# A change to a kernel

A Trainium2 kernel in raw Bass. Each change is traced through the code before it is run; then its result is given, and at the end why.

## The inputs

From the reference program:

~~~python
kernel_name = 'mk_flamingo_gated_d2_seqx_r4_36c070'
~~~

The reference program's inputs, by name, type and shape:

~~~text
x: float32 [8, 256, 512]
ctx_2048: float32 [8, 256, 512]
g_xattn: float32 [2]
g_ffn: float32 [2]
L0_ffn_w_gate_up: float32 [4096, 512]
L0_ffn_w_proj: float32 [512, 2048]
L1_xattn_q_w: float32 [512, 512]
L1_xattn_q_b: float32 [512]
L1_xattn_k_w: float32 [512, 512]
L1_xattn_k_b: float32 [512]
L1_xattn_v_w: float32 [512, 512]
L1_xattn_v_b: float32 [512]
L1_xattn_k_img_w: float32 [512, 512]
L1_xattn_k_img_b: float32 [512]
L1_xattn_v_img_w: float32 [512, 512]
L1_xattn_v_img_b: float32 [512]
L1_xattn_o_w: float32 [512, 512]
L1_xattn_o_b: float32 [512]
L1_xattn_norm_q_w: float32 [512]
L1_xattn_norm_k_w: float32 [512]
L1_xattn_norm_k_img_w: float32 [512]
L1_ffn_w_norm: float32 [512]
L1_ffn_w_gv: float32 [4096, 512]
L1_ffn_w_out: float32 [512, 2048]
~~~

## The kernel

This version passes the check below. Parts that the changes do not touch are left out, as marked.

~~~python
from collections import namedtuple
from contextlib import ExitStack
import concourse.bass as bass
from concourse import mybir
ALU = mybir.AluOpType
ACT = mybir.ActivationFunctionType
F32 = mybir.dt.float32
BF16 = mybir.dt.bfloat16
F16 = mybir.dt.float16
U16T = mybir.dt.uint16
AX_X = mybir.AxisListType.X
P = 128
D = 512
KD = D // P
HID = 2048
KH = HID // P
NB = 8
S = 256
TB = S // P
NT = NB * TB
NH = 16
DH = D // NH
HH = NH // 2
NG = NH // 4
HV = DH + 1
TRI = S + P
SCALE = float(DH) ** -0.5
W_COLS = KD * 2 * HID + KH * D
UP_AT = KD * 2 * HID
W_STEP = W_COLS // NB
UNIT = W_STEP // 3
LN_EPS = 1e-5
MAGIC = 1.5 * 2.0 ** 23
NEG = -1e30
Sems = namedtuple("Sems", """
# ... lines 36 to 42 stand in the diff
    c_ks c_kd c_qs c_qd c_xs c_xd c_row ld_nq
    c_pv c_pvr c_pjq c_qss c_qinv c_qn c_qt c_qtr c_po c_xo c_const c_vb c_vo c_vor c_bias c_xb
    d_st d_line d_hw d_xr d_tq d_q d_sv d_qt d_g d_gu d_sg d_u d_so d_tu d_u16 d_ut d_last d_lasta d_lastv d_y d_res
""".split())
class Own:
    def __init__(self, sem):
        self.sem, self.n = sem, 0
    def up(self):
        self.n += 1
        return self.sem, 1
    def now(self):
        return self.sem, self.n
class Ring:
    def __init__(self, banks, order):
        self.banks, self.order = banks, order
        assert len(order) % len(banks) == 0
        self.index = {o[0]: k for k, o in enumerate(order) if o}
# ... lines 60 to 74 left out
class Places:
    def __init__(self, raised):
        self.raised, self.at, self.last = raised, {}, {}
    def put(self, bank, name, batch):
        sem, n, j, _ = self.raised[name]
        self.at[name, batch] = (bank,) + self.last[bank]
        self.last[bank] = (sem, n * batch + j + 1)
    def turn(self, turn, orders):
        for bank, names in zip((4, 5, 6, 7), orders):
            for name in names.split():
                batch = turn - self.raised[name][3]
                if batch in range(NB) and (name, batch) not in self.at:
                    self.put(bank, name, batch)
def views(arena, plan):
    out, at = {}, 0
    for name, dims, dt in plan:
# ... lines 91 to 95 left out
        v = arena[:, at // 4:at // 4 + (n * size) // 4]
# ... lines 97 to 103 left out
        at += nbytes
    return out, at
def as16(bank, dt):
    return bank.bitcast(dt)
def doubled(v):
    return bass.AP(tensor=v.tensor, offset=v.offset, ap=[v.ap[0], (0, 2), v.ap[1]])
def corners(bank):
    return bank[:, 0:2 * S].rearrange("p (a b) -> p a b", a=2)[:, :, 0:P]
def strip(bank, m):
    return corners(bank)[:, :, m * DH:(m + 1) * DH]
def build(nc, x, ctx, ctxT, gates, w0, w1, wkv, wqo, vec, wnorm, wqk, cols, cst, masks, selq, selc, out):
    with ExitStack() as stack:
# ... lines 116 to 118 left out
        W0 = sb("W0", [P, W_COLS], BF16)
        W1 = sb("W1", [P, W_COLS], BF16)
        ARENA = sb("ARENA", [P, 20416], F32)
        KEEP = [("identf", (P,), F32), ("identb", (P,), BF16), ("ones", (DH,), F32), ("gate", (4,), F32), ("tgate", (4,), F32),
                ("minus_half", (4,), F32), ("abs_sum", (24,), F32), ("scl", (24,), F32), ("wscale", (4,), F32), ("mv", (2, 2), F32),
                ("stats", (2, 6), F32), ("ve", (2,), F32), ("rstd", (2,), F32), ("mean", (2,), F32), ("ss", (3, 8), F32),
                ("sm", (3, 4), F32), ("selc", (4, P), BF16), ("trip", (P,), BF16), ("row", (D,), F32), ("qbias", (D,), BF16), ("cols", (12,), F32),
                ("nqk", (4,), F32), ("mvd", (2, 2), F32), ("statsd", (2, 6), F32), ("rstdd", (2,), F32), ("ri", (2,), F32), ("slope", (2,), F32),
                ("shift", (2,), F32), ("smd", (4, 2), F32), ("sv", (2, 2), F32), ("warm", (2,), F32), ("wmax", (16,), F32), ("hs", (4,), F32), ("yv", (2,), F32), ("yi", (2,), F32), ("um", (2, 4), F32), ("so", (2, 2), F32)]
        keep, kept = views(ARENA, KEEP)
        rest = ARENA[:, (kept + 31) // 32 * 8:]
        def area(a, plan):
            v, used = views(a, plan)
            assert used <= a.free_size() * 4, (used, a.free_size() * 4, plan)
# ... lines 133 to 145 stand in the diff
                            ("neg", (1024,), BF16), ("row", (D,), F32), ("left", (D,), F32)])
        bufB["parts"] = CT.rearrange("p k s -> p (k s)").bitcast(F16).rearrange("p (w n) -> p w n", w=2)
        w0f = W0[:, :].bitcast(F32)
        bufW = area(w0f, [("K", (TB, D), F32), ("KT", (2 * KD, S), F32), ("QT", (2 * KD, S), F32), ("V", (TB, D), F32),
                          ("u", (TB, HID), F32), ("planes", (2 * KD, S), U16T), ("wqk", (D,), F32)])
        bufW.update({n + "16": v for n, v in area(w0f, [("K", (TB, 2 * D), U16T), ("KT", (2 * KD, 2 * S), U16T), ("QT", (2 * KD, 2 * S), U16T)]).items()})
        for n, name in enumerate(("uq16", "uk16")):
            bufW[name] = bufW["u"][:, 0, n * TB * D:(n + 1) * TB * D].bitcast(U16T).rearrange("p (a b) -> p a b", a=TB)
        vbs = bufB["left"].rearrange("p (k c) -> p k c", k=KD)
        bufC = area(below, [("wqo", (2, KD * D), F32), ("F", (TB, D), F32), ("xn", (TB, D), F32), ("PT", (8, 2 * S), F32), ("OT", (KD, S), F32),
                            ("UT", (KH * P,), BF16), ("U16", (HID,), BF16), ("q16", (TB, D), BF16), ("QQ", (TB, D), BF16), ("SG", (2, D), F32),
                            ("h", (TB, D), F32), ("K0", (TB, D), F32), ("sq", (D,), BF16), ("NM", (TB, NH), F32)])
        bufC.update(area(bufC["K0"].rearrange("p a b -> p (a b)"), [("wn", (D,), F32), ("rec", (S,), F32), ("MT", (S,), BF16),
                                                                          ("MHL", (TB, P), BF16)]))
        bufC.update({n + "16": v for n, v in area(below, [("wqo", (2, KD * D), F32), ("F", (TB, 2 * D), U16T), ("xn", (TB, 2 * D), U16T)]).items()})
        CT16 = CT.rearrange("p k s -> p (k s)").bitcast(U16T).rearrange("p (k s) -> p k s", k=KD)
        diag = scrA["raw0"][:, 0, 0:P]
        bank = stack.enter_context(nc.psum_tensor("bank", [P, 8, 512], F32))
        banks = [bank[:, n, :] for n in range(8)]
# ... lines 165 to 168 left out
        def scores_of(first):
            return [(f"sc{g}", s.a_scr, 4, g, late) for g in (first, first + 1)]
        def probs_of(j, first):
            return [(f"pr{g}", s.a_ex, 16, 4 * g + by_bank.index(j), late) for g in (first, first + 1)]
        kv = [[(f"kv{i}", s.a_kvr, 4, i, late * (i // 2))] for i in range(4)]
        gs = [("gs0", s.a_s, 3, 0, 0), ("gs1", s.a_s, 3, 1, late), ("gs2", s.a_s, 3, 2, late)]
        ringA = [Ring([banks[0]], scores_of(0) + [("mt0", s.a_mtr, 2, 0, late)] + scores_of(2) + [("mt1", s.a_mtr, 2, 1, late)]),
                 Ring([banks[1]], scores_of(0) + [("ot2", s.a_otr, 3, 0, 2)] + kv[0] + scores_of(2) + kv[1]),
                 Ring([banks[2]], scores_of(0) + gs[1:3] + scores_of(2) + gs[0:1]),
                 Ring([banks[3]], scores_of(0) + gs[1:3] + scores_of(2) + gs[0:1]),
                 Ring([banks[4]], [("pv1", s.a_pvr, 2, 1, 2)] + probs_of(0, 0) + [("pv0", s.a_pvr, 2, 0, late)] + probs_of(0, 2)),
                 Ring([banks[5]], [("sum1", s.a_sumr, 2, 1, 2)] + probs_of(1, 0) + [("sum0", s.a_sumr, 2, 0, late)] + probs_of(1, 2)),
                 Ring([banks[6]], kv[2] + probs_of(2, 0) + [("ot0", s.a_otr, 3, 1, 2), ("xt0", s.a_xtr, 2, 0, 0)] + probs_of(2, 2)),
                 Ring([banks[7]], kv[3] + probs_of(3, 0) + [("ot1", s.a_otr, 3, 2, 2), ("xt1", s.a_xtr, 2, 1, 0)] + probs_of(3, 2))]
        def staged(b, i):
            return bufA["tmp"][:, i, :] if 4 * b + i < TB else bufA["kv"][:, i % 2, :]
# ... lines 185 to 189 left out
        for g in range(NG):
# ... lines 191 to 198 left out
        places.last = {4: (s.a_pvr, 2 * NB), 5: (s.a_otr, 3 * NB - 2), 6: (s.b_xy, 2 * NB - 1), 7: (s.b_xy, 2 * NB),
# ... lines 200 to 215 left out
        for turn in range(3, NB):
# ... lines 217 to 224 left out
        for k, (name, batch) in enumerate(ends):
            places.put((0, 1, 2, 3, 4, 6, 7, 5)[k % 8], name, batch)
        def bank_c(name, batch):
            n, sem, value = places.at[name, batch]
# ... lines 229 to 241 left out
        for t in range(TB):
            UT[NB - 1, t] = bufC["PT"][:, 2 * t:2 * t + 2, :].rearrange("p a b -> p (a b)").bitcast(BF16)
        UT[NB - 2, 1] = bufC["PT"][:, 5:7, :].rearrange("p a b -> p (a b)").bitcast(BF16)
        U16 = {(d, t): bufC["U16"] for d in range(NB) for t in range(TB)}
        U16[NB - 2, 1] = U16[NB - 1, 1] = bufC["F"].rearrange("p a b -> p (a b)").bitcast(BF16)
        QQ[NB - 1] = bufC["PT"][:, 4, :].bitcast(BF16).rearrange("p (t d) -> p t d", t=TB)
# ... lines 248 to 255 left out
        def half(n):
# ... lines 257 to 259 left out
        def sync_program(sp):
# ... lines 261 to 265 left out
            def load_keys(f):
                if f < NB:
                    sp.wait_ge(s.a_st, max(0, 16 * (f - 1)))
                    sp.dma_start(bufA["KT"][:, f % 2 * KD:(f % 2 + 1) * KD, :], ctxT[:, f * KD * S:(f + 1) * KD * S]
                                 ).then_inc((s.ld_kt0, s.ld_kt1)[f % 2], 16)
            def load_values(f):
                if f < NB:
                    sp.wait_ge(s.a_pv, max(0, 2 * (f - 1)))
                    sp.dma_start(bufA["RV"][:, f % 2 * TB:(f % 2 + 1) * TB, :], ctx[f * TB:(f + 1) * TB, :, :].rearrange("t p d -> p t d")
# ... lines 275 to 292 left out
            sp.dma_start(bufA["wkv"][:, 0, 0:2 * D], wkv[:, 0:2 * D]).then_inc(s.ld_wk, 16)
            sp.dma_start(keep["row"], vec[:, 0:D]).then_inc(s.ld_kb, 16)
            sp.dma_start(bufA["wkv"][:, 0, 2 * D:KD * D], wkv[:, 2 * D:KD * D]).then_inc(s.ld_wk2, 16)
            load_x(0)
            sp.dma_start(pre["cst"], cst).then_inc(s.ld_cst, 16)
# ... lines 298 to 300 left out
            sp.dma_start(bufA["wkv"][:, 1, :], wkv[:, KD * D:2 * KD * D]).then_inc(s.ld_wv, 16)
            sp.dma_start(pre["masks"], masks).then_inc(s.ld_sel, 16)
            sp.dma_start(pre["selq"], selq).then_inc(s.ld_sel, 16)
            sp.dma_start(pre["selc"], selc).then_inc(s.ld_sel, 16)
# ... lines 305 to 345 left out
            sp.wait_ge(s.a_ot, 3 * NB)
# ... lines 347 to 364 left out
            def turn_planes(src, done):
                sp.dma_start_transpose(bufW["planes"].rearrange("p a b -> p (a b)").rearrange("p (n s) -> p n s", s=P),
                                       src.rearrange("p a b -> p (a b)")).then_inc(done, 16)
# ... lines 368 to 396 left out
            def store_out(d, t):
                done = (s.st_out0, s.st_out1)[t]
                sp.wait_ge(s.d_res, TB * d + t + 1)
                sp.wait_ge(done, 16 * d)
                sp.dma_start(out[d * TB + t, :, :], xt_of(d, t)).then_inc(done, 16)
            def store_halves(d, t):
                sp.wait_ge(s.st_out1, 16 * d)
                for n in range(2):
                    sp.wait_ge(s.d_res, TB * d + t + n + 1)
                    sp.dma_start(out[d * TB + t, :, half(n)], xt_of(d, t)[:, half(n)]).then_inc(s.st_out1, 16)
# ... lines 407 to 447 left out
            store_out(c, 0)
            store_out(c, 1)
            store_out(b, 0)
            store_halves(b, 1)
            sp.wait_ge(s.st_out0, 16 * NB)
            sp.wait_ge(s.st_out1, 16 * NB + 16)
        def tensor_program(pe):
            def turned(to, tiles, one):
                for k, tile in enumerate(tiles):
                    mm = pe.transpose(to[:, k * P:(k + 1) * P], tile, one)
# ... lines 458 to 468 stand in the diff
                pe.wait_ge((s.ld_kt0, s.ld_kt1)[b % 2], 16 * (b // 2 + 1))
                if (b, g) == (0, 0):
                    pe.wait_ge(s.const, 3)
                if (b, g) == (NB - 1, 2):
# ... lines 473 to 479 stand in the diff
                                       start=False, stop=(t == 1), skip_group_check=True)
                mm.then_inc(s.a_sc, 1)
            def a_max_turn(turn, b, half):
                pe.wait_ge(*ringA[0].freed(f"mt{half}", turn))
                pe.wait_ge(s.a_mhl, 2 * b + half + 1)
                bank = as16(banks[0], BF16)
                for t in range(TB):
                    mm = pe.transpose(bank[:, t * P:(t + 1) * P], bufA["MHL"][:, 2 * half + t, :], keep["identb"])
                mm.then_inc(s.a_mt, 1)
            def a_probs(b, g):
                QT, KT = (bufA[n][:, b % 2 * KD + g, :] for n in ("QT", "KT"))
                SEL, MT = bufA["selq"][:, g % 2, :], bufA["MTA"][:, g // 2, :]
                pe.wait_ge(s.a_mtr, 2 * b + g // 2 + 1)
                if (b, g) == (0, 0):
                    pe.wait_ge(s.a_kvr, 2)
                if (b, g) == (NB - 1, 0):
                    pe.wait_ge(s.b_xl, 2)
# ... lines 497 to 513 stand in the diff
                RV = bufA["RV"][:, b % 2 * TB:(b % 2 + 1) * TB, :]
# ... lines 515 to 521 stand in the diff
                        for j in range(4):
                            c = (2 * half + n) * P + j * DH
                            mm = pe.matmul(part(pv, j)[:, n * S + q0:(n + 1) * S], RV[:, kb, c:c + DH], bufA["PT"][:, 4 * n + j, at:at + S - q0],
                                           start=(kb == 0), stop=(kb == 1), skip_group_check=True)
# ... lines 526 to 532 stand in the diff
                        at, q0 = kb * S, kb * P
                        for j in range(4):
                            mm = pe.matmul(part(total, j)[:, q0:S], bufA["count"][:, n, :], bufA["PT"][:, 4 * n + j, at:at + S - q0],
                                           start=(kb == 0 and n == 0), stop=(kb == 1 and n == 1), skip_group_check=True)
                mm.then_inc(s.a_sum, 1)
            def a_turn_sums(turn, b):
                if b < NB - 1:
                    pe.wait_ge(*ringA[1].freed("ot2", turn))
                pe.wait_ge(s.a_sumr, 2 * b + 2)
                turned(banks[1 if b < NB - 1 else 5], [scrA["SS"][:, half, t * P:(t + 1) * P] for half in range(2) for t in range(TB)],
                       keep["identf"]).then_inc(s.a_ot, 1)
            def a_turn_out(turn, b):
                pe.wait_ge(s.a_pvr, 2 * b + 2)
                for t in range(TB):
                    pe.wait_ge(*ringA[6 + t].freed(f"ot{t}", turn))
                    turned(banks[6 + t], [bufA["OT"][:, g, t * P:(t + 1) * P] for g in range(NG)], keep["identf"]).then_inc(s.a_ot, 1)
            def a_turn_x(turn, f):
                for t in range(TB):
                    pe.wait_ge(*ringA[6 + t].freed(f"xt{t}", turn))
                    pe.wait_ge(s.a_xn, 2 * f + t + 1)
                    turned(banks[6 + t], [bufA["xn"][:, t, k * P:(k + 1) * P] for k in range(KD)], keep["identf"]).then_inc(s.a_xt, 1)
            def a_project(turn, b, i, ks=range(KD)):
                what, t = i // TB, i % TB
                at = bank_of_kv(b, i)
                bank = banks[at]
                W = bufA["wkv"][:, what, :].rearrange("p (k d) -> p k d", k=KD)
                pe.wait_ge((s.ld_wk, s.ld_wv)[what], 16)
                pe.wait_ge((s.ld_kt0, s.ld_kt1)[b % 2], 16 * (b // 2 + 1))
                if at != 5 and ks[0] == 0:
                    pe.wait_ge(*ringA[at].freed("kv0" if (b, i) == (NB - 1, 3) else f"kv{i}", turn))
                for k in ks:
                    if not what and k == 2:
                        pe.wait_ge(s.ld_wk2, 16)
                    mm = pe.matmul(bank, bufA["KT"][:, b % 2 * KD + k, t * P:(t + 1) * P], W[:, k, :], start=(k == 0), stop=(k == KD - 1))
                if ks[-1] == KD - 1:
                    mm.then_inc(s.a_kv, 1)
            def a_group_sum(turn, b, u):
                n, first = 3 * b + u, 2
                pe.wait_ge(s.a_ab, n + 1)
                for half in range(2):
                    pe.wait_ge(*ringA[first + half].freed(f"gs{u}", turn))
                    mm = pe.matmul(banks[first + half], bufA["block"], scrA["a"][:, n % 4, half * D:(half + 1) * D], start=True, stop=True)
                mm.then_inc(s.a_gs, 1)
            def b_turn_first():
                for t in range(TB):
                    to = banks[6 + t]
                    pe.wait_ge(*((s.a_ex, 16 * (NB - 2) + 14) if t else (s.a_kvr, 4 * NB - 1)))
                    pe.wait_ge(s.b_xn, t + 1)
                    turned(to, [bufB["xn"][:, t, k * P:(k + 1) * P] for k in range(KD)], keep["identf"]).then_inc(s.b_xt, 1)
            def b_gate_up(b, p, parts=(0, 1), sides=(0, 1)):
# ... lines 583 to 585 left out
                if q == 0:
                    pe.wait_ge(s.a_r, 16)
                    pe.wait_ge(s.a_scr, 4 * NB)
# ... lines 589 to 592 left out
                for part_ in parts:
                    bank, col, done = banks[first + part_], part_ * HID + 2 * p * P, (s.b_g, s.b_gu)[part_]
                    for i in sides:
                        for k in range(KD):
                            at = k * 2 * HID + col + i * P
                            pe.matmul(bank[:, i * S:(i + 1) * S], W0[:, at:at + P], xt_half(b, 0)[:, k, :], start=(k == 0), stop=False)
                            mm = pe.matmul(bank[:, i * S:(i + 1) * S], W0[:, at:at + P], xt_half(b, 1)[:, k, :], start=False, stop=(k == KD - 1))
                    if i:
                        mm.then_inc(done, 1)
            def m_weights():
                pe.wait_ge(s.m_in, 1)
                pe.wait_ge(s.a_abs, 3 * NB)
                pe.wait_ge(s.a_mtr, 2 * NB)
                for j in range(4):
                    pe.matmul(part(banks[0], j)[:, 0:P], keep["ones"], diag, start=True, stop=True, skip_group_check=True)
                for j in range(4):
                    mm = pe.matmul(part(banks[0], j)[:, P:P + 24], keep["ones"], keep["abs_sum"], start=True, stop=True, skip_group_check=True)
                mm.then_inc(s.m_tot, 1)
            pe.wait_ge(s.const, 1)
            for n in range(10):
                pe.matmul(banks[7], bufA["MHL"][:, 0, :], bufA["MHL"].rearrange("p a b -> p (a b)"), start=True, stop=True)
# ... lines 614 to 618 left out
            for turn in range(1, NB + 1):
# ... lines 620 to 634 left out
                if end:
                    a_sum(turn, e, 1)
# ... lines 637 to 654 left out
                a_sum(turn, b, 0)
# ... lines 656 to 671 left out
            def b_project(b, p):
# ... lines 673 to 676 left out
                for t in range(TB):
                    if p == 0:
                        pe.wait_ge(*((s.b_xy, 2 * b - 1 + t) if b else (s.a_otr, 3 * NB - 1 + t)))
                    for i in range(2):
                        m = 2 * p + i
                        for what in range(2):
                            mm = pe.matmul(banks[6 + t], hx(q, what)[:, i * S + t * P:i * S + (t + 1) * P], W0[:, UP_AT + m * D:UP_AT + (m + 1) * D],
# ... lines 684 to 692 left out
            WQ = {o: bufC["wqo"][:, n, :].rearrange("p (k d) -> p k d", k=KD) for n, o in enumerate("qo")}
# ... lines 694 to 721 left out
            def c_turn(name, f, src, made, n, done):
                for k in range(2):
# ... lines 724 to 726 left out
                    turned(to, [src[:, t, c * P:(c + 1) * P] for c in (2 * k, 2 * k + 1) for t in range(TB)], keep["identf"]).then_inc(done, 1)
# ... lines 728 to 738 left out
            def c_scores(b, g):
                QT, KT = (bufW[n][:, b % 2 * KD + g, :] for n in ("QT", "KT"))
# ... lines 741 to 746 left out
                for t in range(TB):
                    for j in range(4):
                        mm = pe.matmul(banks[j][:, t * S:(t + 1) * S], part(QT, j)[:, t * P:(t + 1) * P], part(KT, j),
                                       start=(t == 0), stop=(t == 1), skip_group_check=True)
# ... lines 751 to 758 left out
            def c_probs(b, g):
                QT, KT = (bufW[n][:, b % 2 * KD + g, :] for n in ("QT", "KT"))
                pe.wait_ge(s.c_mtr, b + 1)
                pe.wait_ge(s.c_scr, 4 * b + 4)
                for kb in range(TB):
                    for j in range(4):
                        pe.wait_ge(s.c_ex, 8 * b + max(0, 2 * (g - 1) + j // 2 + 1))
                        pe.matmul(banks[j][:, kb * S:(kb + 1) * S], part(KT, j)[:, kb * P:(kb + 1) * P], part(QT, j),
                                  start=(kb == 0), stop=False, skip_group_check=True)
                for kb in range(TB):
                    for j in range(4):
                        mm = pe.matmul(banks[j][:, kb * S:(kb + 1) * S], part(keep["selc"], j)[:, g, :], part(bufC["MT"], j),
                                       start=False, stop=True, skip_group_check=True)
                        if kb == 1:
                            mm.then_inc(s.c_st, 1)
            def c_weigh(b, g):
# ... lines 775 to 778 left out
                for what in range(2):
                    for kb in range(TB):
                        for j in range(4):
                            h = 4 * g + j
                            lhs = keep["ones"] if what else bufW["V"][:, kb, h * DH:(h + 1) * DH]
                            mm = pe.matmul(part(to, j)[:, what * S:(what + 1) * S], lhs, bufC["PT"][:, h % 8, kb * S:(kb + 1) * S],
                                           start=(kb == 0), stop=True, skip_group_check=True)
                mm.then_inc(s.c_pv, 1)
            def d_value_gate(d, j):
                t, n = j // 4, j % 4
                pe.wait_ge(s.d_qt, 16 * (d + 1))
                for name, col, done in ((f"g{j}", HID + n * D, s.d_g), (f"v{j}", n * D, s.d_gu)):
                    to, sem, value = bank_c(name, d)
                    pe.wait_ge(sem, value)
                    for k in range(KD):
                        at = k * 2 * HID + col
                        mm = pe.matmul(to, QQ[d][:, t, k * P:(k + 1) * P], W1[:, at:at + D],
                                       start=(k == 0), stop=(k == KD - 1))
                    mm.then_inc(done, 1)
            def d_turn_last(d, t):
                for n, name in enumerate(("ua", "uv")):
# ... lines 800 to 814 left out
            def d_last_product(d, t):
                pe.wait_ge(s.d_lasta, 1)
                for n, name in enumerate((f"y{t}", "z")):
                    to, sem, value = bank_c(name, d)
                    pe.wait_ge(sem, value)
                    for k in range(KH):
# ... lines 821 to 823 left out
                        mm = pe.matmul(to[:, half(n)], UT[d, t][:, k * P:(k + 1) * P], w[:, half(n)], start=(k == 0), stop=(k == KH - 1))
                    mm.then_inc(s.d_y, 1)
            for b in range(NB):
                last = b == NB - 1
                for p in range(8):
                    if (b, p) == (0, 0):
                        b_gate_up(0, 0, (1,), (1,))
                        a_weigh(NB + 1, NB - 1, 1)
                        a_sum(NB + 1, NB - 1, 1)
# ... lines 833 to 951 left out
            for g in range(1, NG):
# ... lines 953 to 972 left out
        def scalar_program(act):
# ... lines 974 to 996 left out
            def a_probs(b, g):
                for k, j in enumerate(by_bank):
                    h = 4 * g + j
                    act.wait_ge(s.a_sum, 2 * b + g // 2)
                    act.wait_ge(s.a_st, 16 * b + 4 * g + k + 1)
                    act.activation(bufA["PT"][:, h % 8, :], banks[4 + j][:, 0:TRI], ACT.Exp, scale=SCALE).then_inc(s.a_ex, 1)
            def a_weighed(b, half):
                act.wait_ge(s.a_ot, 3 * b)
                act.wait_ge(s.a_pv, 2 * b + half + 1)
                copy(bufA["OT"][:, 2 * half:2 * half + 2, :], banks[4].rearrange("p (a b) -> p a b", a=2)).then_inc(s.a_pvr, 1)
            def a_summed(b, half):
                act.wait_ge(s.a_ot, 3 * b)
                act.wait_ge(s.a_sum, 2 * b + half + 1)
                copy(scrA["SS"][:, half, :], banks[5][:, 0:S]).then_inc(s.a_sumr, 1)
            def a_queries(f, t):
                act.wait_ge(s.a_st, max(0, 16 * (f - 1)))
                act.wait_ge(s.a_xt, 2 * f + t + 1)
                copy(bufA["QT"][:, f % 2 * KD:(f % 2 + 1) * KD, t * P:(t + 1) * P], banks[6 + t].rearrange("p (a b) -> p a b", a=KD)
                     ).then_inc(s.a_xtr, 1)
# ... lines 1016 to 1092 left out
            def b_square(b, p):
                q = 8 * b + p
                if q == 0:
                    act.wait_ge(s.a_sum, 2 * NB)
# ... lines 1097 to 1113 left out
            def c_turn_k(f):
# ... lines 1115 to 1117 left out
                for k in range(2):
                    act.wait_ge(s.c_kt, 2 * f + k + 1)
                    copy(bufW["KT"][:, f % 2 * KD + 2 * k:f % 2 * KD + 2 * k + 2, :], bank_c(f"kt{k}", f)[0].rearrange("p (a b) -> p a b", a=2)
# ... lines 1121 to 1148 left out
            def c_join(to, done, each, ks=(0, 1)):
                for k in ks:
                    copy(to[:, 2 * k:2 * k + 2, :].rearrange("p c (s h) -> p h c s", h=2),
                         bufW["planes"].rearrange("p (h c) s -> p h c s", h=2)[:, :, 2 * k:2 * k + 2, :]).then_inc(done, each)
# ... lines 1153 to 1164 left out
            def c_turn_q(f):
# ... lines 1166 to 1169 left out
                for c in range(KD):
                    act.wait_ge(s.c_qt, 2 * f + c // 2 + 1)
                    act.activation(bufW["QT"][:, f % 2 * KD + c, :], bank_c(f"tq{c // 2}", f)[0][:, c % 2 * S:(c % 2 + 1) * S], ACT.Copy,
                                   scale=keep["nqk"][:, c:c + 1]).then_inc(s.c_qtr, 1)
            def c_probs(b, g):
                for j in (0, 2):
# ... lines 1176 to 1178 left out
                    act.activation(bufC["PT"][:, h % 8:h % 8 + 2, :], bank[:, j:j + 2, :], ACT.Exp, scale=SCALE).then_inc(s.c_ex, 1)
# ... lines 1180 to 1193 left out
            def d_round_u(d, t, n):
                half = bufW["u"][:, t, n * 1024:(n + 1) * 1024]
                act.wait_ge(s.d_so, 2 * d + t + 1)
                act.activation(half, half, ACT.Copy, bias=MAGIC, scale=keep["ss"][:, t, 5:6]).then_inc(s.d_tu, 1)
# ... lines 1198 to 1308 left out
            for g in range(NG):
# ... lines 1310 to 1333 left out
        def vector_program(v):
            own = Own(s.own)
            v.memset(bufA["MHL"].rearrange("p a b -> p (a b)"), 0.0)
            v.memset(keep["minus_half"], -0.5)
            v.memset(keep["ones"], 1.0).then_inc(s.const, 1)
            v.memset(bufA["count"].rearrange("p a b -> p (a b)"), 0.0)
            v.memset(keep["trip"], 0.0).then_inc(*own.up())
            v.wait_ge(*own.now())
            for n in range(2):
                v.memset(bufA["count"][:, n, n:n + 1], 1.0)
            for n in range(3):
                v.memset(keep["trip"][DH * n:DH * n + 1, :], 1.0)
            def stats(f, made, d=""):
# ... lines 1347 to 1354 left out
                v.tensor_scalar(keep["ve" + d], keep["mv" + d][:, :, 1], LN_EPS, None, ALU.add).then_inc(made, 1)
            def normed(f, t, xn, d=""):
                return v.tensor_scalar(xn[:, t, :], xt_of(f, t), keep["mv" + d][:, t, 0:1], keep["rstd" + d][:, t:t + 1],
                                       ALU.subtract, ALU.mult)
            def a_scores(b, g):
                NM = bufA["NM"][:, :, 8 * (g // 2):8 * (g // 2) + 8].rearrange("p t (j n) -> p t j n", n=2)
                v.wait_ge(s.a_sc, 4 * b + g + 1)
                for t in range(TB):
                    got = v.tensor_reduce(NM[:, t, :, g % 2], bank[:, 0:4, t * P:t * P + (t + 1) * P], AX_X, ALU.max, negate=True)
                got.then_inc(s.a_scr, 1)
            def a_max_parts(b, half):
                nm = bufA["NM"][:, :, 8 * half:8 * half + 8].rearrange("p t (j n) -> p t j n", n=2)
                hi, lo = (bufA["MHL"][:, 2 * half:2 * half + 2, :].rearrange("p t (j c) -> p t j c", c=DH)[:, :, :, 2 * n:2 * n + 2]
                          for n in range(2))
                v.wait_ge(s.a_scr, 4 * b + 2 * half + 2)
                v.wait_ge(s.a_mt, max(0, 2 * (b - 1) + half + 1))
                v.tensor_copy(hi, nm).then_inc(*own.up())
                v.wait_ge(*own.now())
                v.tensor_tensor(lo, nm, hi, ALU.subtract).then_inc(s.a_mhl, 1)
            def a_max_rows(b, half):
                v.wait_ge(s.a_st, max(0, 16 * (b - 1) + 8 * half + 8))
                v.wait_ge(s.a_mt, 2 * b + half + 1)
                v.tensor_copy(bufA["MTA"][:, half, :], as16(banks[0], BF16)[:, 0:S]).then_inc(s.a_mtr, 1)
            def a_reciprocals(b):
                v.wait_ge(s.a_ot, 3 * b + 1)
                for t in range(TB):
                    sums = banks[5 if b == NB - 1 else 1].rearrange("p (a t j c) -> p a t j c", a=2, t=TB, c=DH)[:, :, t, :, 0:2]
                    got = v.reciprocal(bufA["rec"][:, t, :].rearrange("p (a n j) -> p a n j", a=2, n=2), sums.rearrange("p a j n -> p a n j"))
                got.then_inc(s.a_otr, 1)
            def a_divide(b):
                v.wait_ge(s.a_otr, 3 * b + 1)
# ... lines 1386 to 1388 left out
                for t in range(TB):
                    r = bufA["rec"][:, t, :]
                    r = bass.AP(tensor=r.tensor, offset=r.offset, ap=[r.ap[0], r.ap[1], (0, DH)])
                    v.wait_ge(s.a_ot, 3 * b + t + 2)
                    v.wait_ge(s.a_xo, max(0, 2 * (b - 1) + t + 1))
                    v.tensor_tensor(bufA["tmp"][:, t, :].rearrange("p (h c) -> p h c", c=DH),
                                    banks[6 + t].rearrange("p (h c) -> p h c", c=DH), r, ALU.mult).then_inc(s.a_otr, 1)
            def a_add_out(b):
                v.wait_ge(s.a_otr, 3 * b + 3)
                for t in range(TB):
                    v.scalar_tensor_tensor(out=xt_of(b, t), in0=bufA["tmp"][:, t, :], scalar=keep["tgate"][:, 0:1], in1=xt_of(b, t),
                                           op0=ALU.mult, op1=ALU.add).then_inc(s.a_xo, 1)
# ... lines 1401 to 1412 left out
            def a_ternary(b, u):
# ... lines 1414 to 1419 left out
                v.tensor_tensor(W0[:, n * UNIT:(n + 1) * UNIT], t, sign, ALU.mult).then_inc(s.a_r, 1)
                if n < 16:
                    v.wait_ge(s.a_r, n + 1)
                    v.tensor_reduce(keep["wmax"][:, n:n + 1], W0[:, n * UNIT:(n + 1) * UNIT], AX_X, ALU.max, apply_absolute_value=True
                                    ).then_inc(*own.up())
            def split_row(row, left, part):
# ... lines 1426 to 1430 left out
                v.tensor_copy(part, left).then_inc(*own.up())
                v.wait_ge(*own.now())
                v.tensor_tensor(left, left, part, ALU.subtract).then_inc(*own.up())
                v.tensor_copy(hi[DH:2 * DH, :], part[DH:2 * DH, :]).then_inc(*own.up())
                v.wait_ge(*own.now())
                v.tensor_copy(hi[2 * DH:3 * DH, :], left[2 * DH:3 * DH, :]).then_inc(s.c_bias, 1)
            def b_turn_first():
                for t in range(TB):
                    part = slice(t * P, (t + 1) * P)
                    v.wait_ge(s.b_xh, t + 1)
                    v.tensor_tensor(xt_half(0, 1)[:, :, part], banks[6 + t].rearrange("p (k s) -> p k s", k=KD), xt_half(0, 0)[:, :, part],
# ... lines 1442 to 1454 left out
            for turn in range(NB + 1):
# ... lines 1456 to 1458 left out
                if back:
                    a_scores(b, 0)
                    if not front:
                        v.wait_ge(s.a_xt, 2 * NB)
                        v.wait_ge(s.b_rstd, 1)
# ... lines 1464 to 1477 left out
                if front:
                    v.wait_ge((s.ld_x0, s.ld_x1)[f % 2], 16 * (f // 2 + 1))
                    stats(f, s.a_ve)
                if turn == 0:
                    v.wait_ge(s.ld_cst, 16)
                    v.tensor_copy(keep["identf"], pre["cst"][:, 0:P])
                    v.tensor_copy(keep["identb"], pre["cst"][:, 0:P])
                    v.tensor_copy(bufA["block"], pre["cst"][:, P:2 * P]).then_inc(s.const, 1)
                if back and not late:
                    a_max_rows(b, 0)
                if front:
                    v.wait_ge(s.a_xt, 2 * f)
                    v.wait_ge(s.a_rstd, f + 1)
                    for t in range(TB):
                        normed(f, t, bufA["xn"]).then_inc(s.a_xn, 1)
                if turn == 0:
                    v.wait_ge(s.ld_gc, 32)
# ... lines 1495 to 1502 stand in the diff
                    a_reciprocals(e)
                if late:
                    a_ternary(b, 0)
                if last >= 0:
                    a_add_out(last)
                if back:
                    if turn == 1:
                        a_scores(b, 2)
                    a_distance(b, 1)
                    if turn > 1:
# ... lines 1513 to 1527 left out
                if turn == NB - 1:
                    stats(0, s.b_ve)
# ... lines 1530 to 1542 left out
            for m, (a, z) in enumerate(((P, P + 16), (P + 16, P + 24))):
# ... lines 1544 to 1546 left out
            for m, n in enumerate((KD * 2 * HID * P, KH * D * P)):
# ... lines 1548 to 1550 left out
            v.reciprocal(keep["ve"], sc[:, 0:2])
            v.memset(keep["scl"], 0.0).then_inc(*own.up())
            v.wait_ge(*own.now())
            v.tensor_scalar(keep["scl"][:, 0:16], keep["scl"][:, 0:16], keep["ve"][:, 0:1], None, ALU.add)
            v.tensor_scalar(keep["scl"][:, 16:24], keep["scl"][:, 16:24], keep["ve"][:, 1:2], None, ALU.add)
            v.reciprocal(sc[:, 2:4], keep["ve"]).then_inc(s.m_scl, 1)
# ... lines 1557 to 1587 left out
            def b_ternary(b, u):
                n = 3 * b + u
                at, raw = n * UNIT, bufB["raw"][:, n % 2, :]
# ... lines 1591 to 1595 left out
                v.tensor_tensor(W1[:, at:at + UNIT], bufB["pos"], bufB["neg"], ALU.subtract).then_inc(s.b_w1, 1)
            def c_scores(b, g):
                NM = bufC["NM"].rearrange("p t (j n) -> p t j n", n=NG)
# ... lines 1599 to 1603 left out
            def c_max_parts(b):
                nm = bufC["NM"].rearrange("p t (j n) -> p t j n", n=NG)
                hi, lo = (bufC["MHL"].rearrange("p t (j c) -> p t j c", c=DH)[:, :, :, NG * n:NG * (n + 1)] for n in range(2))
# ... lines 1607 to 1611 left out
            def c_max_rows(b):
                v.wait_ge(s.c_st, 16 * b)
                v.wait_ge(s.c_mt, b + 1)
                v.tensor_copy(bufC["MT"], as16(bank_c("mt", b)[0], BF16)[:, 0:S]).then_inc(s.c_mtr, 1)
# ... lines 1616 to 1748 left out
            def d_store_halves(d, t):
                v.wait_ge(s.d_xr, 2 * d + t + 1)
                v.wait_ge(s.d_so, 2 * d + t + 1)
                for n, name in enumerate((f"y{t}", "z")):
                    v.wait_ge(s.d_y, 2 * d + t + n + 1)
                    at = xt_of(d, t)[:, half(n)]
                    v.scalar_tensor_tensor(out=at, in0=bank_c(name, d)[0][:, half(n)], scalar=keep["so"][:, d % 2, t:t + 1], in1=at,
# ... lines 1756 to 1781 left out
            for b in range(NB):
                f, last = b + 1, b == NB - 1
                for p in range(8):
# ... lines 1785 to 1802 left out
                    if p == 1 and not last:
                        stats(f, s.b_ve)
                    if p == 2 and not last:
                        v.wait_ge(s.b_xt, 2)
                        v.wait_ge(s.b_rstd, f + 1)
# ... lines 1808 to 1983 left out
            d_value_gate(b, 7)
            d_scale_u(b, 1)
            d_last_integers(b, 1)
            d_store(b, 0)
            d_store_halves(b, 1)
        def pool_program(pool):
            def inverse_root(to, src, n):
                return pool.tensor_tensor(to, src, keep["minus_half"][:, 0:n], ALU.pow)
            pool.wait_ge(s.const, 1)
            def a_add_bias(b, t):
                kv = staged(b, t)
# ... lines 1995 to 2005 stand in the diff
                pool.wait_ge(*own.now())
                pool.tensor_scalar(keep["yi"], keep["yi"], keep["tgate"][:, 2:3], None, ALU.mult).then_inc(s.b_inv, 1)
            def c_rstd(f):
                pool.wait_ge(s.c_ve, f + 1)
                inverse_root(keep["rstd"], keep["ve"], TB).then_inc(s.c_rstd, 1)
            def c_add_bias(f):
                pool.wait_ge(s.c_bias, 2)
                pool.wait_ge(s.c_xn, 2 * f + 2)
                for t in range(TB):
                    pool.tensor_tensor(xt_of(f, t), xt_of(f, t), keep["row"], ALU.add).then_inc(s.c_xb, 1)
            def root_of_mean(to, total, n):
                pool.tensor_scalar(to, total, 1.0 / D, 1e-6, ALU.mult, ALU.add).then_inc(*own.up())
                pool.wait_ge(*own.now())
                return inverse_root(to, to, n)
            def d_line(c):
# ... lines 2021 to 2027 left out
                inverse_root(r, r, TB).then_inc(*own.up())
# ... lines 2029 to 2038 left out
                pool.wait_ge(*own.now())
                inverse_root(ri, ri, TB).then_inc(*own.up())
                pool.wait_ge(*own.now())
                pool.tensor_tensor(ri, ri, r, ALU.mult).then_inc(s.d_line, 1)
            def c_keys_root(f):
                pool.wait_ge(s.c_kss, 2 * f + 2)
                pool.wait_ge(s.c_kn, 2 * f)
                root_of_mean(keep["sm"][:, 2, 2:4], keep["ss"][:, 2, 2:4], 2).then_inc(s.c_kinv, 1)
            def c_queries_root(f, t):
                pool.wait_ge(s.c_qss, 2 * f + t + 1)
                pool.wait_ge(s.c_qn, max(0, 2 * (f - 1) + t + 1))
                root_of_mean(keep["sm"][:, 2, t:t + 1], keep["ss"][:, 2, t:t + 1], 1).then_inc(s.c_qinv, 1)
            own = Own(s.pool_own)
            for b in range(NB):
                if b == 0:
                    pool.wait_ge(s.b_ve, 1)
                    inverse_root(keep["rstd"], keep["ve"], TB).then_inc(s.b_rstd, 1)
                else:
                    b_inverse(b - 1)
                if b + 1 < NB:
                    pool.wait_ge(s.b_ve, b + 2)
                    inverse_root(keep["rstd"], keep["ve"], TB).then_inc(s.b_rstd, 1)
            c_rstd(0)
            c_keys_root(0)
            c_queries_root(0, 0)
            c_queries_root(0, 1)
            c_add_bias(0)
            c_rstd(1)
            for turn in range(1, NB + 2):
                f, c = turn, turn - 2
                if f < NB:
                    c_keys_root(f)
# ... lines 2071 to 2085 left out
        with nc.Block() as block:
            block.sync(sync_program)
            block.gpsimd(pool_program)
            block.scalar(scalar_program)
            block.tensor(tensor_program)
            block.vector(vector_program)
def arrays_of(inputs):
    import numpy as np
    f = {k: np.ascontiguousarray(v) for k, v in inputs.items()}
    def on_parts(w):
        return w.T.reshape(w.shape[1] // P, P, w.shape[0]).transpose(1, 0, 2).reshape(P, -1)
    eye = np.eye(P, dtype=np.float32)
# ... lines 2098 to 2104 stand in the diff
            selq[DH * j + g, g] = selq[DH * j + 2 + g, g] = 1.0
    selc = np.zeros((P, NG, P), np.float32)
    for j in range(4):
        for g in range(NG):
            selc[DH * j + g, g] = selc[DH * j + NG + g, g] = 1.0
    rows = [f["L1_xattn_" + n] for n in ("k_img_b", "q_b", "o_b")]
    cols = [f["L1_xattn_" + n].reshape(KD, P).T for n in ("v_img_b", "norm_q_w", "norm_k_img_w")]
    gates = np.concatenate([f["g_xattn"], f["g_ffn"]])
    a = {
        "x": f["x"].reshape(NT, P, D),
        "ctx": f["ctx_2048"].reshape(NT, P, D),
        "ctxT": f["ctx_2048"].transpose(2, 0, 1).reshape(KD, P, NB, S).transpose(1, 2, 0, 3).reshape(P, -1),
        "gates": np.broadcast_to(gates, (P, 4)),
        "w0": np.concatenate([on_parts(f["L0_ffn_w_gate_up"]), on_parts(f["L0_ffn_w_proj"])], axis=1),
        "w1": np.concatenate([on_parts(f["L1_ffn_w_gv"]), on_parts(f["L1_ffn_w_out"])], axis=1),
        "wkv": np.concatenate([on_parts(f[f"L1_xattn_{n}_w"]) for n in ("k_img", "v_img")], axis=1),
        "wqo": np.concatenate([on_parts(f[f"L1_xattn_{n}_w"]) for n in ("q", "o")], axis=1),
# ... lines 2122 to 2128 stand in the diff
        "selc": selc.reshape(P, NG * P),
    }
    return {k: np.ascontiguousarray(v) for k, v in a.items()}
def kernel(**inputs):
    import concourse.bacc as _bacc
    from concourse import mybir as _mybir
    from concourse.bass_utils import run_bass_kernel_spmd as _run
    arrays = arrays_of(inputs)
    nc = _bacc.Bacc("TRN2", target_bir_lowering=False, num_devices=1)
    args = {k: nc.dram_tensor(f"in_{k}", v.shape, _mybir.dt.from_np(v.dtype), kind="ExternalInput").ap() for k, v in arrays.items()}
    o = nc.dram_tensor("out_0", (NT, P, D), _mybir.dt.float32, kind="ExternalOutput").ap()
    build(nc, **args, out=o)
    r = _run(nc, [{f"in_{k}": v for k, v in arrays.items()}], core_ids=[0])
    return r.results[0]["out_0"].reshape(NB, S, D)
~~~

## The check

Each version is built for the chip and then run in the instruction-level simulator with its race detector on. The run must end, and the outputs must be finite and agree with the reference within bounds. A version can fail by a data race, a semaphore race, a deadlock, NaN or inf, wrong values, a read of memory that it has not written, or a refusal by the build. The simulator fills memory that was never written with NaN and refuses most reads of bytes that still belong to an earlier tile.

## Change 1, to the kernel above

~~~diff
--- before.py
+++ after.py
@@ -36,7 +36,7 @@
     ld_cst ld_gc ld_x0 ld_x1 ld_kt0 ld_kt1 ld_rv0 ld_rv1 ld_w00 ld_w01 ld_w02 ld_w1a ld_w1b ld_wk ld_wk2 ld_wv ld_sel ld_wqo ld_kb ld_row ld_wn
 ld_k0 ld_k1 ld_v0 ld_v1 st_kv0 st_kv1 st_out0 st_out1
     own pool_own const gate m_in m_tot m_scl
-    a_ve a_rstd a_xn a_xt a_xtr a_sc a_scr a_mhl a_mt a_mtr a_st a_ex a_pv a_pvr a_sum a_sumr a_ot a_otr a_xo
+    a_ve a_rstd a_xn a_xt a_xtr a_sc a_scr a_mhl a_mt a_mtr a_st a_ex a_cz a_pv a_pvr a_sum a_sumr a_ot a_otr a_xo
     a_kb a_ab a_sg a_gs a_s a_r a_abs a_kv a_kvr
     b_ve b_rstd b_xn b_xt b_xh b_xl b_x b_g b_gu b_sg b_h b_sq b_acc b_fold b_ss b_me b_inv b_hh b_hl b_pr b_xy b_neg b_w1
     c_ve c_rstd c_xn c_xt c_xtr c_kss c_kinv c_kn c_kt c_ktr c_sc c_scr c_mhl c_mt c_mtr c_st c_ex
@@ -133,13 +133,13 @@
             return v
         bufA = area(rest, [("wkv", (2, KD * D), F32), ("xn", (TB, D), F32), ("QT", (2 * KD, S), F32), ("KT", (2 * KD, S), F32),
                            ("RV", (2 * TB, D), F32), ("PT", (8, TRI), F32), ("OT", (KD, S), F32), ("tmp", (TB, D), F32), ("kv", (2, D), F32),
-                           ("block", (P,), BF16), ("maskS", (4, P), BF16), ("maskT", (4, P), BF16), ("selq", (2, P), BF16), ("count", (2, DH), F32),
+                           ("block", (P,), BF16), ("maskS", (4, P), BF16), ("selq", (2, P), BF16), ("count", (2, DH), F32),
                            ("NM", (TB, NH), F32), ("MHL", (2 * TB, P), BF16), ("MTA", (2, S), BF16), ("rec", (TB, NH), F32)])
         w1f = W1[:, :].bitcast(F32)
         scrA = area(w1f, [("raw0", (3, UNIT), F32), ("raw1", (2, UNIT), F32), ("a", (4, UNIT), BF16), ("sg", (4, UNIT), BF16),
                           ("s", (3, UNIT), BF16), ("t", (UNIT,), BF16), ("m", (UNIT,), BF16),
                           ("SS", (2, S), F32)])
-        pre = area(W0[:, :].bitcast(F32), [("cst", (2 * P,), F32), ("masks", (8 * P,), F32), ("selq", (2 * P,), F32), ("selc", (4 * P,), F32)])
+        pre = area(W0[:, :].bitcast(F32), [("cst", (2 * P,), F32), ("masks", (4 * P,), F32), ("selq", (2 * P,), F32), ("selc", (4 * P,), F32)])
         below, CT = rest[:, 0:rest.free_size() - KD * S], rest[:, rest.free_size() - KD * S:].rearrange("p (k s) -> p k s", k=KD)
         bufB = area(below, [("wqo", (2, KD * D), F32), ("xn", (TB, D), F32), ("XT", (4, KD * S), F16), ("SG", (2, D), F32), ("h", (3, D), F32),
                             ("HX", (6, D), F16), ("acc", (2, D), F32), ("sq", (2, D), F32), ("raw", (2, 1024), F32), ("pos", (1024,), BF16),
@@ -458,11 +458,12 @@
                 return mm
             def part(v, j):
                 return v[j * DH:(j + 1) * DH]
-            def a_mask(to, mask):
+            def a_mask(to):
                 for m in range(4):
                     for j in range(4):
                         one = part(keep["identb"], j)[:, j * DH:(j + 1) * DH]
-                        pe.matmul(strip(to[j], m), part(mask, j)[:, m, :], doubled(one), start=(m == 0), stop=False, skip_group_check=True)
+                        pe.matmul(strip(to[j], m), part(bufA["maskS"], j)[:, m, :], doubled(one), start=(m == 0), stop=False,
+                                  skip_group_check=True)
             def a_scores(b, g):
                 QT, KT = (bufA[n][:, b % 2 * KD + g, :] for n in ("QT", "KT"))
                 pe.wait_ge(s.a_xtr, 2 * b + 2)
@@ -473,7 +474,7 @@
                     pe.wait_ge(s.a_kvr, 4 * NB)
                 for j in range(4):
                     pe.wait_ge(*(ringA[j].freed(f"sc{g}", b + 1) if (b, g, j) != (0, 0, 1) else (s.a_kvr, 1)))
-                a_mask(banks[0:4], bufA["maskS"])
+                a_mask(banks[0:4])
                 for t in range(TB):
                     for j in range(4):
                         mm = pe.matmul(banks[j][:, t * P:t * P + (t + 1) * P], part(QT, j)[:, t * P:(t + 1) * P], part(KT, j)[:, 0:(t + 1) * P],
@@ -497,17 +498,16 @@
                 for j in range(4):
                     if (b, g, j) != (NB - 1, 0, 3):
                         pe.wait_ge(*ringA[4 + j].freed(f"pr{g}", b + 1))
-                a_mask(banks[4:8], bufA["maskT"])
                 for kb in range(TB):
                     at, q0 = kb * S, kb * P
                     for j in range(4):
-                        pe.matmul(banks[4 + j][:, at:at + S - q0], part(KT, j)[:, q0:q0 + P], part(QT, j)[:, q0:S], start=False, stop=False,
+                        pe.matmul(banks[4 + j][:, at:at + S - q0], part(SEL, j), part(MT, j)[:, q0:S], start=(kb == 0), stop=False,
                                   skip_group_check=True)
                 for kb in range(TB):
                     at, q0 = kb * S, kb * P
                     for j in by_bank:
-                        mm = pe.matmul(banks[4 + j][:, at:at + S - q0], part(SEL, j), part(MT, j)[:, q0:S], start=False, stop=True,
-                                       skip_group_check=True)
+                        mm = pe.matmul(banks[4 + j][:, at:at + S - q0], part(KT, j)[:, q0:q0 + P], part(QT, j)[:, q0:S], start=False,
+                                       stop=(kb == 1), skip_group_check=True)
                         if kb == 1:
                             mm.then_inc(s.a_st, 1)
             def a_weigh(turn, b, half):
@@ -515,7 +515,7 @@
                 pv = banks[4]
                 pe.wait_ge(*ringA[4].freed(f"pv{half}", turn))
                 pe.wait_ge((s.ld_rv0, s.ld_rv1)[b % 2], 16 * (b // 2 + 1))
-                pe.wait_ge(s.a_ex, 16 * b + 8 * half + 8)
+                pe.wait_ge(s.a_cz, 4 * b + 2 * half + 2)
                 for n in range(2):
                     for kb in range(TB):
                         at, q0 = kb * S, kb * P
@@ -526,7 +526,7 @@
                 mm.then_inc(s.a_pv, 1)
             def a_sum(turn, b, half):
                 total = banks[5]
-                pe.wait_ge(s.a_ex, 16 * b + 8 * half + 8)
+                pe.wait_ge(s.a_cz, 4 * b + 2 * half + 2)
                 pe.wait_ge(*ringA[5].freed(f"sum{half}", turn))
                 for n in range(2):
                     for kb in range(TB):
@@ -1495,8 +1495,7 @@
                     v.tensor_tensor(keep["nqk"], keep["cols"][:, 4:8], keep["cols"][:, 8:12], ALU.mult).then_inc(s.c_const, 1)
                     v.wait_ge(s.gate, 1)
                     v.wait_ge(s.ld_sel, 48)
-                    for n, to in enumerate((bufA["maskS"], bufA["maskT"])):
-                        v.tensor_copy(to.rearrange("p a b -> p (a b)"), pre["masks"][:, n * 4 * P:(n + 1) * 4 * P])
+                    v.tensor_copy(bufA["maskS"].rearrange("p a b -> p (a b)"), pre["masks"])
                     v.tensor_copy(keep["selc"].rearrange("p a b -> p (a b)"), pre["selc"])
                     v.tensor_copy(bufA["selq"].rearrange("p a b -> p (a b)"), pre["selq"]).then_inc(s.const, 1)
                 if end:
@@ -1995,11 +1994,23 @@
                 pool.wait_ge(s.ld_kb, 16)
                 pool.wait_ge(s.a_kvr, 4 * b + t + 1)
                 pool.tensor_tensor(kv, kv, keep["row"], ALU.add).then_inc(s.a_kb, 1)
-            for f in range(NB):
-                pool.wait_ge(s.a_ve, f + 1)
-                inverse_root(keep["rstd"], keep["ve"], TB).then_inc(s.a_rstd, 1)
-                a_add_bias(f, 0)
-                a_add_bias(f, 1)
+            def a_causal(b, g):
+                PT = bufA["PT"][:, 4 * (g % 2):4 * (g % 2) + 4, :]
+                pool.wait_ge(s.a_ex, 16 * b + 4 * g + 4)
+                for at in (0, S):
+                    on = PT[:, :, at:at + P]
+                    done = pool.affine_select(on, on, [[0, 4], [1, P]], ALU.is_ge, 0.0, base=0, channel_multiplier=-1)
+                done.then_inc(s.a_cz, 1)
+            for turn in range(NB + 1):
+                f, b = turn, turn - 1
+                if f < NB:
+                    pool.wait_ge(s.a_ve, f + 1)
+                    inverse_root(keep["rstd"], keep["ve"], TB).then_inc(s.a_rstd, 1)
+                for g in range(NG):
+                    if b >= 0:
+                        a_causal(b, g)
+                    if f < NB and g % 2 == 0:
+                        a_add_bias(f, g // 2)
             def b_inverse(b):
                 pool.wait_ge(s.b_me, b + 1)
                 inverse_root(keep["yi"], keep["yv"], TB).then_inc(*own.up())
@@ -2098,7 +2109,7 @@
     r = np.arange(P)
     block = (r[:, None] // 64 == r[None, :] // 64).astype(np.float32)
     mask_s = np.where(r[None, :] > r[:, None], NEG, 0.0).astype(np.float32)
-    strips = [np.tile(m.T.reshape(4, DH, P).transpose(1, 0, 2), (4, 1, 1)).reshape(P, 4 * P) for m in (mask_s, mask_s.T)]
+    strips = np.tile(mask_s.T.reshape(4, DH, P).transpose(1, 0, 2), (4, 1, 1)).reshape(P, 4 * P)
     selq = np.zeros((P, 2, P), np.float32)
     for j in range(4):
         for g in range(2):
@@ -2122,7 +2133,7 @@
         "vec": np.broadcast_to(np.concatenate(rows), (P, 3 * D)),
         "wnorm": np.broadcast_to(f["L1_ffn_w_norm"], (P, D)),
         "cst": np.concatenate([eye, block], axis=1),
-        "masks": np.concatenate(strips, axis=1),
+        "masks": strips,
         "wqk": np.broadcast_to(np.concatenate([f["L1_xattn_norm_q_w"], f["L1_xattn_norm_k_img_w"]]), (P, 2 * D)),
         "cols": np.concatenate(cols, axis=1),
         "selq": selq.reshape(P, 2 * P),
~~~

### Trace

1. Hunks in diff order.
 - Semaphore list: `a_cz` added.
 - bufA: `maskT` (1024 bytes) dropped, so `selq`, `count`, `NM`, `MHL`, `MTA`, `rec` move down. `pre["masks"]` shrinks from 8*P to 4*P floats in W0.
 - `a_mask` loses its mask argument; `a_scores` calls it on banks 0-3.
 - PE `a_probs`: mask matmuls on banks 4-7 removed; the SEL/MT product comes first with `start=(kb == 0)`, then KT/QT, which raises `a_st`.
 - `a_weigh` and `a_sum` wait on `a_cz` at 4b+2half+2 instead of `a_ex`.
 - Vector: only `maskS` is copied.
 - Pool: new `a_causal(b, g)` on PT. The loop becomes `for turn in range(NB + 1)`, mixing `a_rstd`, `a_causal` and `a_add_bias`.
 - Host: `strips` is one array; `masks` becomes [P, 4*P].

2. Shapes of the mask path. Host: `mask_s.T.reshape(4, 32, 128).transpose(1, 0, 2)` is (32, 4, 128), tiled to 128 rows and reshaped to (128, 512). `pre["masks"]` has 512 floats and `maskS` has 4*128 bf16. The copy is 512 to 512 elements, so it closes.

3. Space and overlap. bufA used to end at byte 75008 and now ends at 73984. bufB's listed buffers end at 69632, where `block` starts. CT is the last 4096 bytes of `rest`, near byte 71000. Does the shift put a live buffer under an earlier CT write? `count`, the last one that PE reads (in `a_sum(NB+1, NB-1, 1)`), lay within CT's first half and now lies lower. The writers of `parts` are not printed, so nothing is charged here.

4. PSUM flags in `a_probs`. For bank 4+j the first matmul writes columns 0:256 on 128 partitions with `start`. The Trainium skill's PSUM page says this clears the written bits of the whole bank in the written quadrants. The kb=1 product then lands on columns 256:384 with clear bits and overwrites. The KT/QT products at 0:256 and 256:384 add to set bits. Each bank is written only from row tile j. The last writer of bank 4+j is the kb=1 KT matmul carrying `a_st`, and matmuls complete in program order, so exp reads finished sums.

5. The geometry of `a_causal`. PT rows are keys. Columns 0:256 hold queries 0..255 against key block 0; columns 256:384 hold queries 128..255 against key block 1. The diagonal blocks are 0:128 and 256:384, matching `for at in (0, S)` with P columns. The test is col − p ≥ 0: a query at or after the key is kept, otherwise 0.0 is filled. The pattern [[0, 4], [1, P]] matches the view [P, 4, 128]. Slots `4*(g % 2)` agree with `h % 8` for h = 4g+j. The operand is SBUF, legal for this engine.

6. PT ordering. ACT's exp of (b, g) waits `a_sum` at 2b + g//2. Each sum now waits for both selects of its half, so Pool's writes finish before ACT reuses the slots. Pool waits `a_ex` at 16b+4g+4, after the four exps of the group. Unmasked exps above the causal row maximum are replaced before PE reads them. No fault appears here.

7. Middle turns of the Pool queue. At turn f, `a_causal(b, 1)` comes after `a_add_bias(f, 0)`, which waits `a_kvr` at 4f+1. Could PE or ACT need `a_cz` before making that count? The ring of bank 1 puts `kv0` of batch f between scores 0-1 and scores 2-3 of batch b, but the issue lines in PE and ACT are left out. It stays unjudged.

8. The last turn of the Pool queue. At turn = NB = 8, f = 8 is not below NB and b = 7. Pool therefore runs `a_causal(7, 0)` to `a_causal(7, 3)`, waiting `a_ex` at 116, 120, 124 and 128. Only afterwards comes the phase B loop with `pool.wait_ge(s.b_ve, 1)` and `inverse_root(...).then_inc(s.b_rstd, 1)`. Before the change, the old `for f in range(NB)` ended without any wait on batch 7's exps, and `b_rstd` could rise as soon as `stats(0, s.b_ve)` of vector turn 7 was done.
 The question is whether anything leading to batch 7's exps needs `b_rstd`.

9. Vector side of turn 8. The printed order is `a_scores(b, 0)`, then under `if not front:` the waits `v.wait_ge(s.a_xt, 2 * NB)` and `v.wait_ge(s.b_rstd, 1)`. At turn 8 there is no batch 8 to front, so this branch runs with b = 7. The queue stops there until `b_rstd` reaches 1. `a_max_rows(7, 0)`, which makes `a_mtr` 15, needs `a_mt` 15. That needs `a_max_parts(7, 0)`, which waits `a_scr` at 4*7+2 = 30. `a_scores(7, 0)` supplies only 29, so group 1's reduction must also follow the stalled wait.

10. PE and ACT side. PE `a_probs(7, 0)` waits `a_mtr` at 2*7+0+1 = 15. Without it there is no `a_st` of 113 and above, and ACT's exp of (7, 0), which waits `a_st` at 16*7+0+0+1 = 113, never issues. `a_ex` stays at 112 and Pool's wait for 116 never ends. So Pool waits ACT, ACT waits PE, PE waits Vector, and Vector waits Pool for `b_rstd`.

11. Could a hidden line break the cycle, say an earlier `a_max_rows(7, 0)`? A second printed path closes it independently: PE `a_probs(NB - 1, 0)` also does `pe.wait_ge(s.b_xl, 2)`. That count belongs to the first phase B transposes: `b_turn_first` on PE waits `b_xn`, the normalised rows made with `rstd`, which needs `b_rstd`. The first exps of batch 7 were deliberately placed after phase B's first normalisation, while the new Pool order puts that normalisation's root after the exps. The printed Pool program has no other `b_rstd` increment ahead of the loop over b.

12. Weighing. The mask arithmetic, PSUM flags and PT reuse hold. The Pool queue places batch 7's four selects ahead of the `b_rstd` that batch 7's probabilities need. The cycle holds on every schedule, since each wait sits in its own in-order queue. The forecast is a hang around turn 8, before any wrong value can be compared.

Verdict before the run: it deadlocks (chance of passing: 4 in 100).

### Result

The version deadlocked.

~~~text
DeadlockException: Deadlock detected!
simulate(): machine quiescent with 29 timeline(s) still parked — deadlock:
  core 0 I-13229: parked on SemWait { wait: SyncWait { sync_type: semaphore, id: 166, ant_name: Some("s_b_rstd"), wait_mode: sem_ge_imm, wait_value: Some(1), wait_reg: None }, receive_overhead_ns: 7 }
  core 0 I-1939: parked on SemWait { wait: SyncWait { sync_type: semaphore, id: 168, ant_name: Some("s_b_xt"), wait_mode: sem_ge_imm, wait_value: Some(1), wait_reg: None }, receive_overhead_ns: 8 }
  core 0 I-269: parked on SemWait { wait: SyncWait { sync_type: semaphore, id: 164, ant_name: Some("s_a_kvr"), wait_mode: sem_ge_imm, wait_value: Some(32), wait_reg: None }, receive_overhead_ns: 0 }
  core 0 I-6139: parked on SemWait { wait: SyncWait { sync_type: semaphore, id: 167, ant_name: Some("s_b_xn"), wait_mode: sem_ge_imm, wait_value: Some(1), wait_reg: None }, receive_overhead_ns: 29 }
[cut]
~~~

## Trying a fix

Steps 8 to 11 found this: Vector's wait for `s_b_rstd` 1 is parked, as are those for `s_b_xn` 1 and `s_b_xt` 1; the list is cut. Pool must raise `b_rstd` once before `a_causal(7, 0)`, where `b_ve` 1 already suffices.

~~~diff
--- before.py
+++ after.py
@@ -2007,4 +2007,7 @@
                     pool.wait_ge(s.a_ve, f + 1)
                     inverse_root(keep["rstd"], keep["ve"], TB).then_inc(s.a_rstd, 1)
+                else:
+                    pool.wait_ge(s.b_ve, 1)
+                    inverse_root(keep["rstd"], keep["ve"], TB).then_inc(s.b_rstd, 1)
                 for g in range(NG):
                     if b >= 0:
@@ -2062,8 +2065,5 @@
             own = Own(s.pool_own)
             for b in range(NB):
-                if b == 0:
-                    pool.wait_ge(s.b_ve, 1)
-                    inverse_root(keep["rstd"], keep["ve"], TB).then_inc(s.b_rstd, 1)
-                else:
+                if b > 0:
                     b_inverse(b - 1)
                 if b + 1 < NB:
~~~

At turn 8 Pool waits only for `b_ve` 1, which Vector raises in turn 7, and raises `b_rstd` before the selects of batch 7, so the ring of waits opens. The phase B loop no longer repeats that root, so `b_rstd` still totals 8. The remaining risks are a count in the left-out lines that needs batch 6's selects later than turn 7, and `count` now lying at the start of CT. Both look small. Chance of passing: 80 in 100.

The patched version passed the check.

The run confirms that the patched version ends with agreeing outputs in the simulator; it was not run on a chip. The patch cures the fault and gives up no part of the change. The `b_ve` wait adds no order for batch 7, whose probabilities already wait on `b_xl`. Neither hunk was tested alone. The forecast's place for `count` rests on left-out lines of `views`.

## Why change 1 failed

The rule comes from the code: a wait cannot precede, on its own queue, the increment that its condition needs. The message confirms Vector's end of the ring, the wait for `s_b_rstd` 1; Pool's wait for `a_ex` is not among the printed lines and is read from the code. In the passing kernel the Pool loop `for f in range(NB)` never waited on `a_ex`, so `b_rstd` needed `b_ve` 1 and the loop's own waits, up to `a_kvr` 30, but no exp of batch 7. A chip would hang too (not run); the Trainium skill's hang page lists unsatisfiable semaphore waits as a cause of hangs.

The trace in hindsight. The cause was reached. Step 8 decided it, and steps 9 to 11 closed the cycle. Its words that `b_rstd` could rise as soon as `stats(0, s.b_ve)` was done go too far: the old loop also had to pass the wait for `a_kvr` 30 in `a_add_bias(7, 1)`. The verdict does not turn on that. Recounted, the deciding numbers of steps 8 to 10 hold, as do the bufA ends in step 3. The message shows PE at `b_xn`, so the path named in step 11 is where PE stopped; the `a_mtr` wait of step 10 lies behind it. Steps 3 and 7 were left open over unprinted lines. The patched version keeps the same layout and the same order of selects and bias adds, and it passed, so both are settled for the simulator.

To carry over. When work that waits on another engine is added to an in-order queue, list every later increment on that queue and check whether the awaited work depends on one of them, directly or through other engines, above all in the last turn, where the next phase's first step may feed it.
